# A change to a kernel

A Trainium2 kernel in raw Bass. Each change is traced through the code before it is run; then its result is given, and at the end why.

## The inputs

From the reference program:

~~~python
kernel_name = 'mk_seq_preln_d1_jaxref_r8_66da82'
_drawn_inputs = setup_inputs
def setup_inputs(seed: int=0):
    np.random.seed(seed)
    _w = jnp.asarray
    def _L0_attn_setup():
        import jax, jax.numpy as jnp
        import numpy as np
        key = jax.random.key(seed)
        ks = jax.random.split(key, 6)
        Bsz, S, H, N = (4, 512, 128, 32)
        return {'x': jax.random.normal(ks[0], (Bsz, S, H), jnp.float32), 'A': jax.random.normal(ks[1], (N, N), jnp.float32) * 0.01, 'Bm': jax.random.normal(ks[2], (N, N), jnp.float32) * 0.01, 'C': jax.random.normal(ks[3], (H, N), jnp.float32) * 0.01, 'D': jnp.full((H,), 0.01, jnp.float32), 'W_in': jax.random.normal(ks[4], (N, H), jnp.float32) / np.sqrt(H).astype(np.float32), 'b_in': jnp.zeros((N,), jnp.float32)}
    _L0_attn_in = _L0_attn_setup()
    def _L0_ffn_setup():
        import jax, jax.numpy as jnp
        import numpy as np
        D_MODEL = 128
        NUM_EXPERTS = 8
        HIDDEN = 512
        TOP_K = 2
        key = jax.random.key(seed)
        ks = jax.random.split(key, 6)
        x = jax.random.normal(ks[0], (2, 128, D_MODEL), dtype=jnp.float32)
        gate_w = jax.random.normal(ks[1], (NUM_EXPERTS, D_MODEL), dtype=jnp.float32) * (1.0 / np.sqrt(D_MODEL))
        w1 = jax.random.normal(ks[2], (NUM_EXPERTS, HIDDEN, D_MODEL), dtype=jnp.float32) * (1.0 / np.sqrt(D_MODEL))
        b1 = jax.random.normal(ks[3], (NUM_EXPERTS, HIDDEN), dtype=jnp.float32) * 0.01
        w2 = jax.random.normal(ks[4], (NUM_EXPERTS, D_MODEL, HIDDEN), dtype=jnp.float32) * (1.0 / np.sqrt(HIDDEN))
        b2 = jax.random.normal(ks[5], (NUM_EXPERTS, D_MODEL), dtype=jnp.float32) * 0.01
        return {'x': x, 'gate_w': gate_w, 'w1': w1, 'b1': b1, 'w2': w2, 'b2': b2}
    _L0_ffn_in = _L0_ffn_setup()
    _d = {'L0_attn_x': _L0_attn_in['x'], 'L0_attn_A': _L0_attn_in['A'], 'L0_attn_Bm': _L0_attn_in['Bm'], 'L0_attn_C': _L0_attn_in['C'], 'L0_attn_D': _L0_attn_in['D'], 'L0_attn_W_in': _L0_attn_in['W_in'], 'L0_attn_b_in': _L0_attn_in['b_in'], 'L0_ffn_gate_w': _L0_ffn_in['gate_w'], 'L0_ffn_w1': _L0_ffn_in['w1'], 'L0_ffn_b1': _L0_ffn_in['b1'], 'L0_ffn_w2': _L0_ffn_in['w2'], 'L0_ffn_b2': _L0_ffn_in['b2']}
    _x0 = _d['L0_attn_x']
    _d['L0_attn_x'] = jax.random.normal(jax.random.fold_in(jax.random.key(seed), 1), (16, 256, 128), dtype=_x0.dtype)
    del _x0
    return _d
def setup_inputs(seed=0):
    import zlib
    import numpy as np
    out = dict(_drawn_inputs(seed))
    spreads = {'L0_attn_D': (0.009999999776482582, 0.6), 'L0_attn_b_in': (0.0, 0.8)}
    factors = {'L0_attn_A': 8.0,
     'L0_attn_Bm': 3.528,
     'L0_attn_C': 3.329,
     'L0_attn_W_in': 3.179,
     'L0_ffn_b1': 8.0,
     'L0_ffn_b2': 8.0}
    for name, (base, spread) in spreads.items():
        noise = np.random.default_rng([zlib.crc32(name.encode()), seed]).standard_normal(out[name].shape)
        drawn = base * np.exp(spread * noise) if base else spread * noise
        out[name] = jnp.asarray(drawn.astype(out[name].dtype))
    for name, factor in factors.items():
        out[name] = (out[name] * factor).astype(out[name].dtype)
    return out
~~~

## The kernel

This version passes the check below. Lines that stand in the diff are not repeated here, as marked.

~~~python
import concourse.bass as bass
from concourse import mybir
from contextlib import ExitStack
FP32 = mybir.dt.float32
ALU = mybir.AluOpType
ACT = mybir.ActivationFunctionType
AX = mybir.AxisListType
P = 128
D = 128
N = 32
J = 4
TILES = 8
COLS = TILES * J
SEQ_CHUNKS = 64
SEQS = 2
G = 4
GT = TILES // G
DOUBLINGS = 6
E = 8
# ... lines 20 to 26 stand in the diff
            return ctx.enter_context(nc.sbuf_tensor(name, shape, dt))
        def sem(name):
            return ctx.enter_context(nc.semaphore(name))
        bank = [ctx.enter_context(nc.psum_tensor(f"bank{k}", [P, 512], FP32)) for k in range(8)]
        x_sb = sb("x_sb", [P, TILES, J, D])
        A_sb = sb("A_sb", [N, N])
        AT_sb = sb("AT_sb", [N, N])
        BmT_sb = sb("BmT_sb", [N, N])
        Bm_sb = sb("Bm_sb", [N, N])
        CT_sb = sb("CT_sb", [N, D])
        Win_sb = sb("Win_sb", [N, D])
# ... lines 38 to 50 stand in the diff
        sq = sb("sq", [N, DOUBLINGS, 2, N])
        sqrep = sb("sqrep", [N, DOUBLINGS, G, N])
        bd = sb("bd", [P, DOUBLINGS, P])
        Gst = sb("Gst", [D, (2 * J - 1) * N])
        Msum = sb("Msum", [N, J, N])
        v0 = sb("v0", [N, 1])
        BA = sb("BA", [N, P])
        hbias = sb("hbias", [P, 1])
        bdC = sb("bdC", [P, J, D])
        Rc = sb("Rc", [P, J, D])
        stats = sb("stats", [P, COLS, 6])
        mean = sb("mean", [P, COLS])
        var = sb("var", [P, COLS])
# ... lines 64 to 87 stand in the diff
        s_v = sem("s_v")
        s_a = sem("s_a")
        s_set = sem("s_set")
        s_st = sem("s_st")
        s_var = sem("s_var")
        s_sd = sem("s_sd")
        s_xh = sem("s_xh")
        s_T = sem("s_T")
        s_xhT = sem("s_xhT")
        s_H = sem("s_H")
        s_hloc = sem("s_hloc")
        s_e = sem("s_e")
        s_sc = sem("s_sc")
        s_car = sem("s_car")
        s_y = sem("s_y")
        s_x2 = sem("s_x2")
        s_xd = sem("s_xd")
        s_T2 = sem("s_T2")
        s_xhT2 = sem("s_xhT2")
# ... lines 107 to 152 stand in the diff
                    pool.wait_ge(s_x[h], 16)
# ... lines 154 to 166 stand in the diff
                act.wait_ge(s_var, layer + 1)
                nc.scalar.activation(sd[:, :], var[:, :], ACT.Sqrt).then_inc(s_sd, 1)
            root(0)
            with act.Fori(0, TILES) as i:
                act.wait_ge(s_T, i + 1)
                nc.scalar.activation(xhT[:, i, :, :], bank[0][:, :], ACT.Identity).then_inc(s_xhT, 1)
                act.wait_ge(s_H, i + 1)
                nc.scalar.activation(hloc[:, i, :], bank[1][:, 0:P], ACT.Identity,
                                     bias=hbias[:, :]).then_inc(s_hloc, 1)
            root(1)
            with act.Fori(0, TILES) as i:
# ... lines 178 to 196 stand in the diff
            def link(ins):
                chain[0] += 1
                ins.then_inc(s_v, 1)
                dve.wait_ge(s_v, chain[0])
            nc.vector.memset(Gst[:], 0.0)
# ... lines 202 to 208 stand in the diff
            nc.vector.tensor_copy(ATpow[:, 1, :], AT_sb[:, :]).then_inc(s_set, 1)
            S = bank[7]
            dve.wait_ge(s_pe, 1)
            nc.vector.tensor_copy(v0[:, :], bank[5][0:N, 0:1])
            for k in range(2, J + 1):
                dve.wait_ge(s_pe, k)
                nc.vector.tensor_copy(Apow[:, k, :], S[0:N, 0:N])
                nc.vector.tensor_copy(ATpow[:, k, :], S[0:N, N:2 * N]).then_inc(s_set, 1)
            link(nc.vector.tensor_copy(sq[:, 0, :, :].rearrange("n a m -> n (a m)"), S[0:N, 0:2 * N]))
            for k in range(J + 1):
                nc.vector.tensor_copy(ATrep[:, k, :, :], ATpow[:, k, :].unsqueeze(1).to_broadcast([N, G, N]))
            nc.vector.tensor_copy(Msum[:, 0, :], Apow[:, 0, :])
            link(nc.vector.tensor_tensor(Msum[:, 1, :], Apow[:, 0, :], Apow[:, 1, :], ALU.add))
            link(nc.vector.tensor_tensor(Msum[:, 2, :], Msum[:, 1, :], Apow[:, 2, :], ALU.add))
            nc.vector.tensor_tensor(Msum[:, 3, :], Msum[:, 2, :], Apow[:, 3, :], ALU.add).then_inc(s_set, 1)
            for k in range(DOUBLINGS):
                nc.vector.tensor_copy(sqrep[:, k, :, :],
                                      sq[:, k, 1, :].unsqueeze(1).to_broadcast([N, G, N])).then_inc(s_set, 1)
                dve.wait_ge(s_pe, J + 1 + k)
                if k < DOUBLINGS - 1:
                    nc.vector.tensor_copy(sq[:, k + 1, :, :].rearrange("n a m -> n (a m)"), S[0:N, 0:2 * N])
                for g in range(G):
                    last = nc.vector.tensor_copy(bd[N * g:N * g + N, k, N * g:N * g + N],
                                                 S[N * g:N * g + N, 2 * N:3 * N])
                if k < DOUBLINGS - 1:
                    link(last)
                else:
                    last.then_inc(s_set, 1)
            dve.wait_ge(s_pe, J + 1 + DOUBLINGS)
            nc.vector.tensor_copy(BA[:, :], S[0:N, 0:P]).then_inc(s_set, 1)
            dve.wait_ge(s_pe, J + 2 + DOUBLINGS)
            nc.vector.tensor_copy(Gst[:, (J - 1) * N:(2 * J - 1) * N], S[:, 0:J * N])
            nc.vector.tensor_copy(hbias[:, :], S[:, J * N:J * N + 1]).then_inc(s_set, 1)
            dve.wait_ge(s_pe, J + 3 + DOUBLINGS)
            nc.vector.tensor_copy(Rc[:, :, :].rearrange("n j d -> n (j d)"), bank[6][:, :]).then_inc(s_set, 1)
            def statistics(i, src):
                for j in range(J):
                    last = nc.vector.bn_stats(stats[:, bass.ds(J * i + j, 1), :].rearrange("p a s -> p (a s)"),
                                              src[:, i, j, :])
                last.then_inc(s_st, 1)
            def moments(layer):
                dve.wait_ge(s_st, TILES * (layer + 1))
                nc.vector.tensor_tensor(mean[:, :], stats[:, :, 1], stats[:, :, 4], ALU.add)
                nc.vector.tensor_tensor(tn[:, :], stats[:, :, 1], stats[:, :, 4], ALU.subtract)
                link(nc.vector.tensor_tensor(var[:, :], stats[:, :, 2], stats[:, :, 5], ALU.add))
                nc.vector.tensor_scalar(mean[:, :], mean[:, :], 0.5, None, ALU.mult)
                link(nc.vector.tensor_tensor(tn[:, :], tn[:, :], tn[:, :], ALU.mult))
                link(nc.vector.tensor_scalar(tn[:, :], tn[:, :], 0.25, EPS, ALU.mult, ALU.add))
                nc.vector.scalar_tensor_tensor(var[:, :], var[:, :], 1.0 / D, tn[:, :],
                                               ALU.mult, ALU.add).then_inc(s_var, 1)
                dve.wait_ge(s_sd, layer + 1)
                link(nc.vector.reciprocal(rs[:, :], sd[:, :]))
                link(nc.vector.tensor_tensor(tn[:, :], rs[:, :], rs[:, :], ALU.mult))
                link(nc.vector.tensor_tensor(tn[:, :], tn[:, :], var[:, :], ALU.mult))
                link(nc.vector.tensor_scalar(tn[:, :], tn[:, :], -0.5, 1.5, ALU.mult, ALU.add))
# ... lines 264 to 270 stand in the diff
            for h in range(2):
                dve.wait_ge(s_x[h], 16)
            with dve.Fori(0, TILES) as i:
                statistics(i, x_sb)
            moments(0)
            with dve.Fori(0, TILES) as i:
                normalise(i, x_sb)
            dve.wait_ge(s_hloc, TILES)
            for g in range(G):
                last = nc.vector.tensor_copy(
                    ebuf[N * g:N * g + N, :, 1:],
                    hloc[P - N:P, GT * g:GT * g + GT, :].rearrange("n t (s c) -> n (t s) c", s=SEQS))
            last.then_inc(s_e, 1)
            for k in range(DOUBLINGS):
                step = 1 << k
                dve.wait_ge(s_sc, k + 1)
                dve.wait_ge(s_e, k + 1)
                nc.vector.tensor_tensor(
                    ebuf[:, :, 1 + step:], ebuf[:, :, 1 + step:],
                    bank[2][:, 0:GT * P].rearrange("n (s c) -> n s c", c=SEQ_CHUNKS)[:, :, 0:SEQ_CHUNKS - step],
                    ALU.add).then_inc(s_e, 1)
            dve.wait_ge(s_e, DOUBLINGS + 1)
            nc.vector.tensor_copy(cbuf[:, :, :].rearrange("n t (s c) -> n (t s) c", s=SEQS),
                                  ebuf[:, :, 0:SEQ_CHUNKS]).then_inc(s_car, 1)
            dve.wait_ge(s_xd, TILES)
            for i in range(TILES):
                dve.wait_ge(s_y, i + 1)
                x_tile = x_sb[:, i, :, :].rearrange("q j d -> q (j d)")
                nc.vector.tensor_tensor(x_tile, x_tile, bank[i % 2][:, :], ALU.add).then_inc(s_x2, 1)
                dve.wait_ge(s_x2, i + 1)
                statistics(i, x_sb)
# ... lines 302 to 354 stand in the diff
                pe.wait_ge(s_set, k - 1)
                mm(S[0:N, 0:N], AT_sb[:, :], Apow[:, k - 1, :], start=True, stop=True)
                mm(S[0:N, N:2 * N], A_sb[:, :], ATpow[:, k - 1, :], start=True, stop=True).then_inc(s_pe, 1)
            for k in range(DOUBLINGS):
                pe.wait_ge(s_set, J + 2 + k)
                mm(S[0:N, 0:N], sq[:, k, 1, :], sq[:, k, 0, :], start=True, stop=True)
                mm(S[0:N, N:2 * N], sq[:, k, 0, :], sq[:, k, 1, :], start=True, stop=True)
                mm(S[:, 2 * N:3 * N], sqrep[:, k, :, :].rearrange("n g m -> n (g m)"), ident[0:N, 0:N],
                   start=True, stop=True).then_inc(s_pe, 1)
            base = J + 1 + DOUBLINGS
            pe.wait_ge(s_set, base + 1)
            mm(S[0:N, 0:P], Bm_sb[:, :], Apow[:, 0:J, :].rearrange("n j m -> n (j m)"),
               start=True, stop=True).then_inc(s_pe, 1)
            pe.wait_ge(s_set, base + 2)
            mm(S[:, 0:P], Win_sb[:, :], BA[:, :], start=True, stop=True)
            mm(S[:, P:P + 1], Msum[:, :, :].rearrange("n j m -> n (j m)"), v0[:, :],
               start=True, stop=True).then_inc(s_pe, 1)
            for j in range(J):
                last = mm(bank[6][:, j * D:j * D + D], ATrep[:, j + 1, :, :].rearrange("n g m -> n (g m)"),
                          CT_sb[:, :], start=True, stop=True)
            last.then_inc(s_pe, 1)
            pe.wait_ge(s_set, base + 4)
# ... lines 377 to 383 stand in the diff
                    last = mm(bank[1][:, 0:P], Gst[:, (J - 1 - j) * N:(2 * J - 1 - j) * N], xhT[:, i, j, :],
                              start=(j == 0), stop=(j == J - 1))
                last.then_inc(s_H, 1)
            for k in range(DOUBLINGS):
                pe.wait_ge(s_e, k + 1)
                mm(bank[2][:, 0:GT * P].rearrange("n (s c) -> n s c", c=SEQ_CHUNKS), bd[:, k, :], ebuf[:, :, 1:],
                   start=True, stop=True).then_inc(s_sc, 1)
            pe.wait_ge(s_car, 1)
            for i in range(TILES):
                g = i // GT
                if i >= 2:
                    pe.wait_ge(s_x2, i - 1)
                mm(bank[i % 2][:, :], hloc[:, i, :], bdC[:, :, :].rearrange("n j d -> n (j d)"),
                   start=True, stop=False)
                mm(bank[i % 2][:, :], cbuf[N * g:N * g + N, i % GT, :],
                   Rc[N * g:N * g + N, :, :].rearrange("n j d -> n (j d)"), start=False, stop=True).then_inc(s_y, 1)
            pe.wait_ge(s_x2, TILES)
# ... lines 401 to 440 stand in the diff
    import concourse.bacc as bacc
    from concourse.bass_utils import run_bass_kernel_spmd
    a = [np.asarray(v) for v in (L0_attn_x, L0_attn_A, L0_attn_Bm, L0_attn_C, L0_attn_D, L0_attn_W_in, L0_attn_b_in,
                                 L0_ffn_gate_w, L0_ffn_w1, L0_ffn_b1, L0_ffn_w2, L0_ffn_b2)]
    x, A, Bm, C, Dv, W_in, b_in, gate_w, w1, b1, w2, b2 = a
# ... lines 446 to 462 stand in the diff
~~~

## The check

Each version is built for the chip and then run in the instruction-level simulator with its race detector on. The run must end, and the outputs must be finite and agree with the reference within bounds. A version can fail by a data race, a semaphore race, a deadlock, NaN or inf, wrong values, a read of memory that it has not written, or a refusal by the build. The simulator fills memory that was never written with NaN and refuses most reads of bytes that still belong to an earlier tile.

## Change 1, to the kernel above

~~~diff
--- before.py
+++ after.py
@@ -20,7 +20,21 @@
 HID = 512
 HC = HID // P
 EPS = 1e-5
-def build(nc, x, A, AT, BmT, Bm, CT, Dv, W_in, b_in, gateT, w1T, b1, w2T, b2, out):
+TOKENS = TILES * J * P
+TOP = 2
+B = 2 * P
+UB = B // P
+NB = (TOP * TOKENS + E * (B - 1)) // B
+NU = NB * UB
+ROW = D + E
+WST = HID + HC * D + HC + 1
+RING = 4
+LOOPED = (NB - RING + 1) // RING * RING
+HALF = TOKENS // 2
+FP16 = mybir.dt.float16
+BF16 = mybir.dt.bfloat16
+I32 = mybir.dt.int32
+def build(nc, x, A, AT, BmT, Bm, CT, Dv, W_in, b_in, gateT, wall, xg, out):
     ctx = ExitStack()
     with ctx:
         def sb(name, shape, dt=FP32):
@@ -38,13 +52,19 @@
         bin_sb = sb("bin_sb", [N, 1])
         Dbc = sb("Dbc", [P, D])
         gateT_sb = sb("gateT_sb", [D, E])
-        w1_sb = sb("w1_sb", [D, E, HID])
-        b1_sb = sb("b1_sb", [P, E * HC])
-        w2_sb = sb("w2_sb", [P, E, HC, D])
-        b2_sb = sb("b2_sb", [D, E])
+        w_sb = sb("w_sb", [P, E, WST])
         ident = sb("ident", [P, P])
-        esel = sb("esel", [E, E, P])
         eiota = sb("eiota", [P, COLS, E])
+        lower = sb("lower", [P, P], BF16)
+        ones = sb("ones", [P, P], BF16)
+        restart = sb("restart", [P, E, COLS])
+        steps = sb("steps", [P, E, TOKENS // B])
+        biota = sb("biota", [1, NB, E])
+        riota = sb("riota", [P, P], FP16)
+        uiota = sb("uiota", [P, NU], FP16)
+        code = sb("code", [P, TOP * COLS])
+        spare = sb("spare", [P, NB, UB])
+        zrow = sb("zrow", [P, ROW])
         Apow = sb("Apow", [N, J + 1, N])
         ATpow = sb("ATpow", [N, J + 1, N])
         ATrep = sb("ATrep", [N, J + 1, G, N])
@@ -64,24 +84,43 @@
         sd = sb("sd", [P, COLS])
         rs = sb("rs", [P, COLS])
         tn = sb("tn", [P, COLS])
-        xh = sb("xh", [P, TILES, J, D])
+        xh = sb("xh", [P, TILES, J, ROW])
         xhT = sb("xhT", [D, TILES, J, P])
         hloc = sb("hloc", [P, TILES, P])
         ebuf = sb("ebuf", [P, GT * SEQS, SEQ_CHUNKS + 1])
         cbuf = sb("cbuf", [P, GT, P])
         lg = sb("lg", [P, COLS, E])
-        comb = sb("comb", [P, COLS, E])
-        tmp = sb("tmp", [P, 4, COLS, E])
+        ex = sb("ex", [P, COLS, E])
+        pr = sb("pr", [P, COLS, E])
+        oh = sb("oh", [P, TOP, COLS, E])
+        both = sb("both", [P, COLS, E], BF16)
         r1 = sb("r1", [P, 6, COLS])
-        combT = sb("combT", [E, TILES, J * P])
-        hsb = sb("hsb", [P, HC, 512])
-        bcs = sb("bcs", [P, 512])
-        tt = sb("tt", [P, 512])
-        acc = sb("acc", [P, 512])
+        tot = sb("tot", [P, E, COLS])
+        upto = sb("upto", [P, E, COLS])
+        cmp_ = sb("cmp_", [P, E, TOKENS // B])
+        nblk = sb("nblk", [P, E])
+        cum = sb("cum", [P, E])
+        first = sb("first", [P, E])
+        bcmp = sb("bcmp", [1, NB, E])
+        bexp = sb("bexp", [1, NB])
+        bexp_i = sb("bexp_i", [1, NB], I32)
+        slot = sb("slot", [P, TOP * COLS])
+        slot_i = sb("slot_i", [P, 3, TOP * COLS], I32)
+        s_in = sb("s_in", [P, 2, TOP * COLS])
+        R = sb("R", [P, TOP * COLS, P], FP16)
+        O = sb("O", [P, TOP * COLS, NU], FP16)
+        dc = sb("dc", [P, 2, NU])
+        idx = sb("idx", [P, NU], I32)
+        xr = sb("xr", [P, RING, UB, ROW])
+        xgT = sb("xgT", [D, 2, B])
+        wst = sb("wst", [P, 2, WST])
+        hsb = sb("hsb", [P, HC, B])
+        yT = sb("yT", [D, B])
+        ys = sb("ys", [P, 2, UB, D])
         s_small = sem("s_small")
         s_x = [sem(f"s_x{i}") for i in range(2)]
-        s_w1 = sem("s_w1")
-        s_w2 = sem("s_w2")
+        s_w = sem("s_w")
+        s_const = sem("s_const")
         s_id = sem("s_id")
         s_pool = sem("s_pool")
         s_pe = sem("s_pe")
@@ -107,46 +146,85 @@
         s_g = sem("s_g")
         s_exp = sem("s_exp")
         s_lgm = sem("s_lgm")
-        s_cT = sem("s_cT")
-        s_cTs = sem("s_cTs")
+        s_zero = sem("s_zero")
+        s_both = sem("s_both")
+        s_rank = sem("s_rank")
+        s_share = sem("s_share")
+        s_res = sem("s_res")
+        s_rows = sem("s_rows")
+        s_RO = sem("s_RO")
+        s_idx = sem("s_idx")
+        s_be = sem("s_be")
+        s_dec = sem("s_dec")
+        s_gat = [sem(f"s_gat{k}") for k in range(RING)]
+        s_tx = sem("s_tx")
+        s_xgT = sem("s_xgT")
+        s_wst = sem("s_wst")
         s_up = sem("s_up")
         s_h = sem("s_h")
-        s_bc = sem("s_bc")
-        s_bcs = sem("s_bcs")
         s_dn = sem("s_dn")
-        s_free = sem("s_free")
-        s_add = sem("s_add")
-        s_oT = sem("s_oT")
-        s_yo = sem("s_yo")
-        s_out = sem("s_out")
+        s_yT = sem("s_yT")
+        s_ot = sem("s_ot")
+        s_ys = sem("s_ys")
+        s_sca = [sem(f"s_sca{k}") for k in range(2)]
         block = ctx.enter_context(nc.Block())
         x_v = x.rearrange("(i q j) d -> i q (j d)", q=P, j=J)
-        out_v = out.rearrange("(i q j) d -> i q (j d)", q=P, j=J)
-        SMALL = 11 + G
+        out_v = out[0:TOKENS, :].rearrange("(i q j) d -> i q (j d)", q=P, j=J)
+        xg_v = xg[0:TOKENS, :].rearrange("(i q j) w -> i q j w", q=P, j=J)
+        CONSTS = 3 + 6 + 2 * TOP + 2
+        SMALL = 9 + G
+        def scattered(k, turn=0):
+            return 16 * UB * (turn * (RING // 2) + k // 2 + 2)
         @block.sync
         def _(sp):
             for h in range(2):
                 sp.dma_start(x_sb[:, 4 * h:4 * h + 4, :, :].rearrange("q i j d -> q i (j d)"),
                              x_v[4 * h:4 * h + 4].rearrange("i q n -> q i n")).then_inc(s_x[h], 16)
-            sp.dma_start(w1_sb[:, :, :], w1T).then_inc(s_w1, 16)
-            sp.dma_start(w2_sb[:, :, :, :], w2T).then_inc(s_w2, 16)
+            sp.dma_start(w_sb[:, :, :], wall).then_inc(s_w, 16)
             with sp.Fori(0, TILES) as i:
-                sp.wait_ge(s_yo, i + 1)
+                sp.wait_ge(s_x2, i + 1)
                 sp.dma_start(out_v[bass.ds(i, 1)].rearrange("a q n -> q (a n)"),
-                             x_sb[:, bass.ds(i, 1), :, :].rearrange("q a j d -> q (a j d)")).then_inc(s_out, 16)
-            sp.wait_ge(s_out, 16 * TILES)
+                             x_sb[:, bass.ds(i, 1), :, :].rearrange("q a j d -> q (a j d)")).then_inc(s_res, 16)
+            with sp.Fori(0, TILES) as i:
+                sp.wait_ge(s_xh, TILES + i + 1)
+                sp.dma_start(xg_v[bass.ds(i, 1), :, :, 0:D].rearrange("a q j d -> q (a j) d"),
+                             xh[:, bass.ds(i, 1), :, 0:D].rearrange("q a j d -> q (a j) d")).then_inc(s_rows, 16)
+            sp.wait_ge(s_share, 1)
+            for i in range(TILES):
+                sp.dma_start(xg_v[i, :, :, D:ROW], xh[:, i, :, D:ROW]).then_inc(s_rows, 16)
         @block.gpsimd
         def _(pool):
             nc.gpsimd.memset(ident[:], 0.0).then_inc(s_id, 1)
-            nc.gpsimd.memset(esel[:], 1.0).then_inc(s_id, 1)
             nc.gpsimd.memset(bdC[:], 0.0).then_inc(s_id, 1)
-            pool.wait_ge(s_id, 3)
+            pool.wait_ge(s_id, 2)
             nc.gpsimd.affine_select(out=ident[:], in_=ident[:], compare_op=ALU.not_equal, fill=1.0, base=0,
                                     pattern=[[-1, P]], channel_multiplier=1).then_inc(s_pool, 1)
-            nc.gpsimd.affine_select(out=esel[:], in_=esel[:], compare_op=ALU.is_equal, fill=0.0, base=0,
-                                    pattern=[[-1, E], [0, P]], channel_multiplier=1).then_inc(s_pool, 1)
-            nc.gpsimd.iota(eiota[:], [[0, COLS], [-1, E]], base=E, channel_multiplier=0,
-                           allow_small_or_imprecise_dtypes=True).then_inc(s_pool, 1)
+            nc.gpsimd.memset(zrow[:], 0.0).then_inc(s_zero, 1)
+            pool.wait_ge(s_zero, 1)
+            for u in range(UB):
+                past = TOKENS + P * u
+                nc.gpsimd.dma_start(out[past:past + P, :], zrow[:, 0:D]).then_inc(s_sca[0], 16)
+                nc.gpsimd.dma_start(xg[past:past + P, :], zrow[:, :]).then_inc(s_sca[1], 16)
+            nc.gpsimd.memset(ones[:], 1.0).then_inc(s_const, 1)
+            nc.gpsimd.memset(lower[:], 1.0).then_inc(s_const, 1)
+            nc.gpsimd.memset(restart[:], 1.0).then_inc(s_const, 1)
+            def count(dst, pattern, base=0, q=0):
+                nc.gpsimd.iota(dst, pattern, base=base, channel_multiplier=q,
+                               allow_small_or_imprecise_dtypes=True).then_inc(s_const, 1)
+            count(eiota[:], [[0, COLS], [-1, E]], base=E)
+            count(steps[:], [[0, E], [B, TOKENS // B]])
+            count(biota[:], [[1, NB], [0, E]])
+            count(riota[:], [[1, P]])
+            count(uiota[:], [[1, NU]])
+            for m in range(2 * TOP):
+                count(code[:, m * COLS // 2:(m + 1) * COLS // 2], [[J * P, TILES // 2], [1, J]],
+                      base=1 if m % 2 else -HALF, q=J)
+            count(spare[:], [[0, NB], [P, UB]], base=TOKENS - HALF, q=1)
+            pool.wait_ge(s_const, 3)
+            nc.gpsimd.affine_select(out=lower[:], in_=lower[:], compare_op=ALU.is_gt, fill=0.0, base=0,
+                                    pattern=[[1, P]], channel_multiplier=-1).then_inc(s_const, 1)
+            nc.gpsimd.affine_select(out=restart[:], in_=restart[:], compare_op=ALU.not_equal, fill=0.0, base=0,
+                                    pattern=[[0, E], [1, COLS]], channel_multiplier=0).then_inc(s_const, 1)
             pool.wait_ge(s_small, 16 * SMALL)
             with pool.Fori(0, TILES) as i:
                 for h in range(2):
@@ -154,13 +232,41 @@
                 pool.wait_ge(s_xh, i + 1)
                 nc.gpsimd.tensor_tensor(x_sb[:, i, :, :], x_sb[:, i, :, :],
                                         Dbc[:, :].unsqueeze(1).to_broadcast([P, J, D]), ALU.add).then_inc(s_xd, 1)
+            def gather(b):
+                if b >= RING:
+                    pool.wait_ge(s_ys, b - RING + 1)
+                for u in range(UB):
+                    nc.gpsimd.indirect_dma_start(
+                        out=xr[:, b % RING, u, :], out_offset=None, in_=xg,
+                        in_offset=bass.IndirectOffsetOnAxis(ap=idx[:, UB * b + u:UB * b + u + 1], axis=0),
+                    ).then_inc(s_gat[b % RING], 16)
+            def scatter(b):
+                pool.wait_ge(s_ys, b + 1)
+                pool.wait_ge(s_sca[(b + 1) % 2], scattered(b - 1))
+                for u in range(UB):
+                    nc.gpsimd.indirect_dma_start(
+                        out=out, in_=ys[:, b % 2, u, :], in_offset=None, compute_op=ALU.add,
+                        out_offset=bass.IndirectOffsetOnAxis(ap=idx[:, UB * b + u:UB * b + u + 1], axis=0),
+                    ).then_inc(s_sca[b % 2], 16)
+            pool.wait_ge(s_dec, 1)
+            pool.wait_ge(s_rows, 16 * 2 * TILES)
+            pool.wait_ge(s_sca[1], 16 * UB)
+            for b in range(RING - 1):
+                gather(b)
+            pool.wait_ge(s_res, 16 * TILES)
+            for b in range(NB):
+                if b + RING - 1 < NB:
+                    gather(b + RING - 1)
+                scatter(b)
+            for b in (NB - 2, NB - 1):
+                pool.wait_ge(s_sca[b % 2], scattered(b))
         @block.scalar
         def _(act):
             for dst, src in ((A_sb, A), (AT_sb, AT), (BmT_sb, BmT), (Bm_sb, Bm), (CT_sb, CT), (Win_sb, W_in),
-                             (bin_sb, b_in), (gateT_sb, gateT), (b1_sb, b1), (b2_sb, b2)):
+                             (bin_sb, b_in), (gateT_sb, gateT)):
                 act.dma_start(dst[:, :], src).then_inc(s_small, 16)
             act.dma_start(Dbc[:, :], Dv.rearrange("(a d) -> a d", a=1).to_broadcast([P, D])).then_inc(s_small, 16)
-            act.wait_ge(s_id, 3)
+            act.wait_ge(s_id, 2)
             for g in range(G):
                 act.dma_start(bdC[N * g:N * g + N, g, :], CT).then_inc(s_small, 16)
             def root(layer):
@@ -178,19 +284,36 @@
                 act.wait_ge(s_T2, i + 1)
                 nc.scalar.activation(xhT[:, i, :, :], bank[0][:, :], ACT.Identity).then_inc(s_xhT2, 1)
             act.wait_ge(s_lgm, 1)
-            nc.scalar.activation(tmp[:, 1, :, :], tmp[:, 0, :, :], ACT.Exp).then_inc(s_exp, 1)
-            with act.Fori(0, TILES) as i:
-                act.wait_ge(s_cT, i + 1)
-                nc.scalar.activation(combT[:, i, :], bank[0][0:E, :], ACT.Identity).then_inc(s_cTs, 1)
-            with act.Fori(0, TILES) as i:
-                for e in range(E):
-                    act.wait_ge(s_bc, E * i + e + 1)
-                    act.wait_ge(s_free, E * i + e + 1)
-                    nc.scalar.activation(bcs[:, :], bank[4][:, :], ACT.Identity).then_inc(s_bcs, 1)
-                    for c in range(HC):
-                        act.wait_ge(s_up, HC * (E * i + e) + c + 1)
-                        nc.scalar.activation(hsb[:, c, :], bank[c][:, :], ACT.Relu,
-                                             bias=b1_sb[:, HC * e + c:HC * e + c + 1]).then_inc(s_h, 1)
+            nc.scalar.activation(ex[:, :, :], lg[:, :, :], ACT.Exp).then_inc(s_exp, 1)
+            def stage(b, k):
+                e = nc.scalar.value_load(bexp_i[0:1, bass.ds(b, 1)], min_val=0, max_val=E - 1)
+                nc.scalar.activation(wst[:, k % 2, :], w_sb[:, bass.ds(e, 1), :].rearrange("p a n -> p (a n)"),
+                                     ACT.Identity).then_inc(s_wst, 1)
+            def hidden(b, k):
+                for c in range(HC):
+                    act.wait_ge(s_up, HC * b + c + 1)
+                    nc.scalar.activation(hsb[:, c, :], bank[c][:, 0:B], ACT.Relu,
+                                         bias=wst[:, k % 2, WST - 1 - HC + c:WST - HC + c]).then_inc(s_h, 1)
+            act.wait_ge(s_w, 16)
+            act.wait_ge(s_be, 1)
+            stage(0, 0)
+            stage(1, 1)
+            act.wait_ge(s_wst, 2)
+            hidden(0, 0)
+            with act.Fori(0, LOOPED // RING) as turn:
+                for k in range(RING):
+                    b = RING * turn + k
+                    hidden(b + 1, k + 1)
+                    act.wait_ge(s_yT, b + 1)
+                    stage(b + 2, k)
+                    act.wait_ge(s_wst, b + 3)
+            for b in range(LOOPED, NB):
+                if b + 1 < NB:
+                    hidden(b + 1, b + 1)
+                if b + 2 < NB:
+                    act.wait_ge(s_yT, b + 1)
+                    stage(b + 2, b)
+                    act.wait_ge(s_wst, b + 3)
         @block.vector
         def _(dve):
             chain = [0]
@@ -202,7 +325,7 @@
             nc.vector.memset(bd[:], 0.0)
             link(nc.vector.memset(ebuf[:], 0.0))
             dve.wait_ge(s_small, 16 * SMALL)
-            dve.wait_ge(s_pool, 3)
+            dve.wait_ge(s_pool, 1)
             nc.vector.tensor_copy(Apow[:, 0, :], ident[0:N, 0:N])
             nc.vector.tensor_copy(ATpow[:, 0, :], ident[0:N, 0:N])
             nc.vector.tensor_copy(Apow[:, 1, :], A_sb[:, :])
@@ -264,7 +387,7 @@
                 link(nc.vector.tensor_tensor(rs[:, :], rs[:, :], tn[:, :], ALU.mult))
             def normalise(i, src):
                 for j in range(J):
-                    last = nc.vector.tensor_scalar(xh[:, i, j, :], src[:, i, j, :],
+                    last = nc.vector.tensor_scalar(xh[:, i, j, 0:D], src[:, i, j, :],
                                                    mean[:, bass.ds(J * i + j, 1)], rs[:, bass.ds(J * i + j, 1)],
                                                    ALU.subtract, ALU.mult)
                 last.then_inc(s_xh, 1)
@@ -302,53 +425,112 @@
             moments(1)
             with dve.Fori(0, TILES) as i:
                 normalise(i, x_sb)
+            dve.wait_ge(s_const, CONSTS)
             dve.wait_ge(s_g, 1)
-            l, ex, pr, oh = tmp[:, 0, :, :], tmp[:, 1, :, :], tmp[:, 2, :, :], tmp[:, 3, :, :]
-            def wide(a):
-                return a.unsqueeze(2).to_broadcast([P, COLS, E])
+            def wide(a, n=E):
+                return a.unsqueeze(2).to_broadcast([P, a.shape[1], n])
             G3 = bank[5][:, 0:COLS * E].rearrange("p (t e) -> p t e", e=E)
-            link(nc.vector.tensor_copy(lg[:, :, :], G3))
-            link(nc.vector.tensor_reduce(r1[:, 0, :], lg[:, :, :], AX.X, ALU.max))
-            nc.vector.tensor_tensor(l, lg[:, :, :], wide(r1[:, 0, :]), ALU.subtract).then_inc(s_lgm, 1)
+            link(nc.vector.tensor_reduce(r1[:, 0, :], G3, AX.X, ALU.max))
+            nc.vector.tensor_tensor(lg[:, :, :], G3, wide(r1[:, 0, :]), ALU.subtract).then_inc(s_lgm, 1)
             dve.wait_ge(s_lgm, 1)
-            link(nc.vector.scalar_tensor_tensor(pr, l, 0.0, eiota[:, :, :], ALU.is_equal, ALU.mult))
-            link(nc.vector.tensor_reduce(r1[:, 1, :], pr, AX.X, ALU.max))
-            link(nc.vector.tensor_tensor(oh, eiota[:, :, :], wide(r1[:, 1, :]), ALU.is_equal))
-            link(nc.vector.scalar_tensor_tensor(pr, oh, -3e38, l, ALU.mult, ALU.add))
-            link(nc.vector.tensor_reduce(r1[:, 2, :], pr, AX.X, ALU.max))
-            link(nc.vector.tensor_tensor(pr, pr, wide(r1[:, 2, :]), ALU.is_equal))
-            link(nc.vector.tensor_tensor(pr, pr, eiota[:, :, :], ALU.mult))
-            link(nc.vector.tensor_reduce(r1[:, 3, :], pr, AX.X, ALU.max))
-            link(nc.vector.tensor_tensor(pr, eiota[:, :, :], wide(r1[:, 3, :]), ALU.is_equal))
-            link(nc.vector.tensor_tensor(oh, oh, pr, ALU.add))
+            link(nc.vector.scalar_tensor_tensor(pr[:, :, :], lg[:, :, :], 0.0, eiota[:, :, :],
+                                                ALU.is_equal, ALU.mult))
+            link(nc.vector.tensor_reduce(r1[:, 1, :], pr[:, :, :], AX.X, ALU.max))
+            link(nc.vector.tensor_tensor(oh[:, 0, :, :], eiota[:, :, :], wide(r1[:, 1, :]), ALU.is_equal))
+            link(nc.vector.scalar_tensor_tensor(pr[:, :, :], oh[:, 0, :, :], -3e38, lg[:, :, :], ALU.mult, ALU.add))
+            link(nc.vector.tensor_reduce(r1[:, 2, :], pr[:, :, :], AX.X, ALU.max))
+            link(nc.vector.tensor_tensor(pr[:, :, :], pr[:, :, :], wide(r1[:, 2, :]), ALU.is_equal))
+            link(nc.vector.tensor_tensor(pr[:, :, :], pr[:, :, :], eiota[:, :, :], ALU.mult))
+            link(nc.vector.tensor_reduce(r1[:, 3, :], pr[:, :, :], AX.X, ALU.max))
+            link(nc.vector.tensor_tensor(oh[:, 1, :, :], eiota[:, :, :], wide(r1[:, 3, :]), ALU.is_equal))
+            nc.vector.tensor_tensor(both[:, :, :], oh[:, 0, :, :], oh[:, 1, :, :], ALU.add).then_inc(s_both, 1)
             dve.wait_ge(s_exp, 1)
-            link(nc.vector.tensor_reduce(r1[:, 4, :], ex, AX.X, ALU.add))
+            link(nc.vector.tensor_reduce(r1[:, 4, :], ex[:, :, :], AX.X, ALU.add))
             link(nc.vector.reciprocal(r1[:, 4, :], r1[:, 4, :]))
-            link(nc.vector.tensor_tensor(pr, ex, wide(r1[:, 4, :]), ALU.mult))
-            link(nc.vector.tensor_tensor(pr, pr, oh, ALU.mult))
-            link(nc.vector.tensor_reduce(r1[:, 4, :], pr, AX.X, ALU.add))
+            dve.wait_ge(s_both, 1)
+            link(nc.vector.tensor_tensor(pr[:, :, :], ex[:, :, :], wide(r1[:, 4, :]), ALU.mult))
+            link(nc.vector.tensor_tensor(pr[:, :, :], pr[:, :, :], both[:, :, :], ALU.mult))
+            link(nc.vector.tensor_reduce(r1[:, 4, :], pr[:, :, :], AX.X, ALU.add))
             link(nc.vector.reciprocal(r1[:, 4, :], r1[:, 4, :]))
-            nc.vector.tensor_tensor(comb[:, :, :], pr, wide(r1[:, 4, :]), ALU.mult).then_inc(s_free, 1)
-            with dve.Fori(0, TILES) as i:
-                for e in range(E):
-                    if e >= 2:
-                        dve.wait_ge(s_add, (E - 1) * i + e - 1)
-                    dve.wait_ge(s_bcs, E * i + e + 1)
-                    dve.wait_ge(s_dn, E * i + e + 1)
-                    nc.vector.scalar_tensor_tensor((tt if e else acc)[:, :], bank[5][:, :], b2_sb[:, e:e + 1],
-                                                   bcs[:, :], ALU.add, ALU.mult).then_inc(s_free, 1)
-                    if e:
-                        dve.wait_ge(s_free, E * i + e + 2)
-                        nc.vector.tensor_tensor(acc[:, :], acc[:, :], tt[:, :], ALU.add).then_inc(s_add, 1)
-                dve.wait_ge(s_oT, i + 1)
-                x_tile = x_sb[:, bass.ds(i, 1), :, :].rearrange("q a j d -> q (a j d)")
-                nc.vector.tensor_tensor(x_tile, x_tile, bank[6][:, :], ALU.add).then_inc(s_yo, 1)
+            nc.vector.tensor_tensor(xh[:, :, :, D:ROW].rearrange("q i j e -> q (i j) e"), pr[:, :, :],
+                                    wide(r1[:, 4, :]), ALU.mult).then_inc(s_share, 1)
+            dve.wait_ge(s_rank, 1)
+            link(nc.vector.tensor_copy(tot[:, :, :], bank[7][:, 0:COLS * E].rearrange("p (t e) -> p e t", e=E)))
+            link(nc.vector.tensor_tensor_scan(upto[:, :, :].rearrange("p e t -> p (e t)"),
+                                              restart[:, :, :].rearrange("p e t -> p (e t)"),
+                                              tot[:, :, :].rearrange("p e t -> p (e t)"), 0.0, ALU.mult, ALU.add))
+            nc.vector.tensor_tensor(tot[:, :, :], upto[:, :, :], tot[:, :, :], ALU.subtract)
+            link(nc.vector.tensor_tensor(cmp_[:, :, :], wide(upto[:, :, COLS - 1], TOKENS // B), steps[:, :, :],
+                                         ALU.is_gt))
+            link(nc.vector.tensor_reduce(nblk[:, :], cmp_[:, :, :], AX.X, ALU.add))
+            link(nc.vector.tensor_tensor_scan(cum[:, :], ones[:, 0:E], nblk[:, :], 0.0, ALU.mult, ALU.add))
+            link(nc.vector.tensor_tensor(first[:, :], cum[:, :], nblk[:, :], ALU.subtract))
+            nc.vector.tensor_tensor(bcmp[:, :, :], biota[:, :, :], cum[0:1, :].unsqueeze(1).to_broadcast([1, NB, E]),
+                                    ALU.is_ge)
+            link(nc.vector.scalar_tensor_tensor(tot[:, :, :], wide(first[:, :], COLS), float(B), tot[:, :, :],
+                                                ALU.mult, ALU.add))
+            link(nc.vector.tensor_reduce(bexp[:, :], bcmp[:, :, :], AX.X, ALU.add))
+            nc.vector.tensor_scalar(bexp_i[:, :], bexp[:, :], float(E - 1), None, ALU.min).then_inc(s_be, 1)
+            link(nc.vector.tensor_tensor(lg[:, :, :], bank[6][:, 0:COLS * E].rearrange("p (t e) -> p t e", e=E),
+                                         tot[:, :, :].rearrange("p e t -> p t e"), ALU.add))
+            for k in range(TOP):
+                link(nc.vector.tensor_tensor(oh[:, k, :, :], oh[:, k, :, :], lg[:, :, :], ALU.mult))
+            link(nc.vector.tensor_reduce(slot[:, :], oh[:, :, :, :].rearrange("p k t e -> p (k t) e"), AX.X, ALU.add))
+            link(nc.vector.tensor_copy(slot_i[:, 0, :], slot[:, :]))
+            nc.vector.tensor_scalar(slot_i[:, 1, :], slot_i[:, 0, :], P - 1, None, ALU.bitwise_and)
+            link(nc.vector.tensor_scalar(slot_i[:, 2, :], slot_i[:, 0, :], P.bit_length() - 1, None,
+                                         ALU.logical_shift_right))
+            link(nc.vector.tensor_copy(s_in[:, :, :], slot_i[:, 1:3, :]))
+            with dve.Fori(0, TOP * COLS // 8) as t:
+                for m in range(8):
+                    n = 8 * t + m
+                    nc.vector.tensor_scalar(R[:, bass.ds(n, 1), :].rearrange("p a r -> p (a r)"), riota[:, :],
+                                            s_in[:, 0, bass.ds(n, 1)], None, ALU.is_equal)
+                    last = nc.vector.tensor_scalar(O[:, bass.ds(n, 1), :].rearrange("p a u -> p (a u)"), uiota[:, :],
+                                                   s_in[:, 1, bass.ds(n, 1)], code[:, bass.ds(n, 1)],
+                                                   ALU.is_equal, ALU.mult)
+                last.then_inc(s_RO, 1)
+            dve.wait_ge(s_idx, 1)
+            a = bank[4][:, 0:NU]
+            nc.vector.scalar_tensor_tensor(dc[:, 1, :], a, 0.0, spare[:, :, :].rearrange("p b u -> p (b u)"),
+                                           ALU.is_equal, ALU.mult)
+            link(nc.vector.tensor_scalar(dc[:, 0, :], a, 0.0, -1.0, ALU.is_gt, ALU.mult))
+            link(nc.vector.scalar_tensor_tensor(dc[:, 0, :], a, float(HALF), dc[:, 0, :], ALU.add, ALU.add))
+            nc.vector.tensor_tensor(idx[:, :], dc[:, 0, :], dc[:, 1, :], ALU.add).then_inc(s_dec, 1)
+            def rows_in(b, k):
+                dve.wait_ge(s_tx, b + 1)
+                nc.vector.tensor_copy(xgT[:, k % 2, :], bank[6][:, 0:B]).then_inc(s_xgT, 1)
+            def rows_out(turn, k):
+                b = RING * turn + k
+                dve.wait_ge(s_dn, b + 1)
+                nc.vector.tensor_scalar(yT[:, :], bank[4][:, 0:B], wst[:, k % 2, WST - 1:WST], None,
+                                        ALU.add).then_inc(s_yT, 1)
+                e = nc.vector.value_load(bexp_i[0:1, bass.ds(b, 1)], min_val=0, max_val=E - 1)
+                dve.wait_ge(s_ot, b + 1)
+                dve.wait_ge(s_sca[k % 2], scattered(k - 2, turn))
+                for u in range(UB):
+                    last = nc.vector.tensor_scalar(ys[:, k % 2, u, :], bank[5][:, u * P:u * P + P],
+                                                   xr[:, k, u, bass.ds(e + D, 1)], None, ALU.mult)
+                last.then_inc(s_ys, 1)
+            dve.wait_ge(s_wst, 2)
+            rows_in(0, 0)
+            rows_in(1, 1)
+            with dve.Fori(0, LOOPED // RING) as turn:
+                for k in range(RING):
+                    b = RING * turn + k
+                    rows_out(turn, k)
+                    rows_in(b + 2, k)
+            for b in range(LOOPED, NB):
+                turn, k = b // RING, b % RING
+                rows_out(turn, k)
+                if b + 2 < NB:
+                    rows_in(b + 2, k)
         @block.tensor
         def _(pe):
             S = bank[7]
             mm = nc.tensor.matmul
             pe.wait_ge(s_small, 16 * SMALL)
-            pe.wait_ge(s_pool, 3)
+            pe.wait_ge(s_pool, 1)
             pe.wait_ge(s_set, 1)
             mm(bank[5][0:N, 0:1], BmT_sb[:, :], bin_sb[:, :], start=True, stop=True).then_inc(s_pe, 1)
             for k in range(2, J + 1):
@@ -377,7 +559,7 @@
             for i in range(TILES):
                 pe.wait_ge(s_xh, i + 1)
                 for j in range(J):
-                    last = nc.tensor.transpose(bank[0][:, j * P:j * P + P], xh[:, i, j, :], ident[:, :])
+                    last = nc.tensor.transpose(bank[0][:, j * P:j * P + P], xh[:, i, j, 0:D], ident[:, :])
                 last.then_inc(s_T, 1)
                 pe.wait_ge(s_xhT, i + 1)
                 for j in range(J):
@@ -401,40 +583,65 @@
             for i in range(TILES):
                 pe.wait_ge(s_xh, TILES + i + 1)
                 for j in range(J):
-                    last = nc.tensor.transpose(bank[0][:, j * P:j * P + P], xh[:, i, j, :], ident[:, :])
+                    last = nc.tensor.transpose(bank[0][:, j * P:j * P + P], xh[:, i, j, 0:D], ident[:, :])
                 last.then_inc(s_T2, 1)
                 pe.wait_ge(s_xhT2, i + 1)
                 for j in range(J):
                     c = (J * i + j) * E
                     last = mm(bank[5][:, c:c + E], xhT[:, i, j, :], gateT_sb[:, :], start=True, stop=True)
             last.then_inc(s_g, 1)
-            pe.wait_ge(s_free, 1)
-            for i in range(TILES):
-                if i:
-                    pe.wait_ge(s_cTs, i)
-                for j in range(J):
-                    last = nc.tensor.transpose(bank[0][0:E, j * P:j * P + P], comb[:, J * i + j, :], ident[:, :])
-                last.then_inc(s_cT, 1)
-            pe.wait_ge(s_cTs, TILES)
-            pe.wait_ge(s_w1, 16)
-            pe.wait_ge(s_w2, 16)
-            with pe.Fori(0, TILES) as i:
-                for e in range(E):
-                    mm(bank[4][:, :], esel[:, e, :], combT[:, bass.ds(i, 1), :].rearrange("e a n -> e (a n)"),
-                       start=True, stop=True).then_inc(s_bc, 1)
-                    for c in range(HC):
-                        mm(bank[c][:, :], w1_sb[:, e, c * P:c * P + P],
-                           xhT[:, bass.ds(i, 1), :, :].rearrange("d a j q -> d (a j q)"),
-                           start=True, stop=True).then_inc(s_up, 1)
-                    pe.wait_ge(s_free, E * i + e + 1)
-                    for c in range(HC):
-                        pe.wait_ge(s_h, HC * (E * i + e) + c + 1)
-                        last = mm(bank[5][:, :], w2_sb[:, e, c, :], hsb[:, c, :], start=(c == 0), stop=(c == HC - 1))
-                    last.then_inc(s_dn, 1)
-                pe.wait_ge(s_add, (E - 1) * i + E - 1)
-                for j in range(J):
-                    last = nc.tensor.transpose(bank[6][:, j * P:j * P + P], acc[:, j * P:j * P + P], ident[:, :])
-                last.then_inc(s_oT, 1)
+            pe.wait_ge(s_const, CONSTS)
+            pe.wait_ge(s_both, 1)
+            mm(bank[6][:, 0:COLS * E], lower[:, :], both[:, :, :].rearrange("p t e -> p (t e)"), start=True, stop=True)
+            mm(bank[7][:, 0:COLS * E], ones[:, :], both[:, :, :].rearrange("p t e -> p (t e)"),
+               start=True, stop=True).then_inc(s_rank, 1)
+            for n in range(TOP * COLS):
+                if n % 8 == 0:
+                    pe.wait_ge(s_RO, n // 8 + 1)
+                last = mm(bank[4][:, 0:NU], R[:, n, :], O[:, n, :], start=(n == 0), stop=(n == TOP * COLS - 1))
+            last.then_inc(s_idx, 1)
+            def rows_in(turn, k):
+                pe.wait_ge(s_gat[k], 16 * UB * (turn + 1))
+                for u in range(UB):
+                    last = nc.tensor.transpose(bank[6][:, u * P:u * P + P], xr[:, k, u, 0:D], ident[:, :])
+                last.then_inc(s_tx, 1)
+            def up(b, k):
+                pe.wait_ge(s_wst, b + 1)
+                pe.wait_ge(s_xgT, b + 1)
+                for c in range(HC):
+                    mm(bank[c][:, 0:B], wst[:, k % 2, c * P:c * P + P], xgT[:, k % 2, :],
+                       start=True, stop=True).then_inc(s_up, 1)
+            def down(b, k):
+                for c in range(HC):
+                    pe.wait_ge(s_h, HC * b + c + 1)
+                    last = mm(bank[4][:, 0:B], wst[:, k % 2, HID + c * D:HID + c * D + D], hsb[:, c, :],
+                              start=(c == 0), stop=(c == HC - 1))
+                last.then_inc(s_dn, 1)
+            def rows_out(b):
+                pe.wait_ge(s_yT, b + 1)
+                for u in range(UB):
+                    last = nc.tensor.transpose(bank[5][:, u * P:u * P + P], yT[:, u * P:u * P + P], ident[:, :])
+                last.then_inc(s_ot, 1)
+            rows_in(0, 0)
+            pe.wait_ge(s_xgT, 1)
+            rows_in(0, 1)
+            up(0, 0)
+            down(0, 0)
+            with pe.Fori(0, LOOPED // RING) as turn:
+                for k in range(RING):
+                    b = RING * turn + k
+                    up(b + 1, k + 1)
+                    rows_out(b)
+                    rows_in(turn + (k + 2) // RING, (k + 2) % RING)
+                    down(b + 1, k + 1)
+            for b in range(LOOPED, NB):
+                if b + 1 < NB:
+                    up(b + 1, b + 1)
+                rows_out(b)
+                if b + 2 < NB:
+                    rows_in((b + 2) // RING, (b + 2) % RING)
+                if b + 1 < NB:
+                    down(b + 1, b + 1)
 def kernel(L0_attn_x, L0_attn_A, L0_attn_Bm, L0_attn_C, L0_attn_D, L0_attn_W_in, L0_attn_b_in,
            L0_ffn_gate_w, L0_ffn_w1, L0_ffn_b1, L0_ffn_w2, L0_ffn_b2):
     import numpy as np
@@ -446,17 +653,17 @@
     laid = {
         "x": x.reshape(TILES * J * P, D), "A": A, "AT": A.T, "BmT": Bm.T, "Bm": Bm, "CT": C.T, "Dv": Dv,
         "W_in": W_in, "b_in": b_in.reshape(N, 1), "gateT": gate_w.T,
-        "w1T": w1.transpose(2, 0, 1),
-        "b1": b1.reshape(E, HC, P).transpose(2, 0, 1).reshape(P, E * HC),
-        "w2T": w2.transpose(0, 2, 1).reshape(E, HC, P, D).transpose(2, 0, 1, 3),
-        "b2": b2.T,
+        "wall": np.concatenate([w1.transpose(2, 0, 1),
+                                w2.transpose(0, 2, 1).reshape(E, HC, P, D).transpose(2, 0, 1, 3).reshape(P, E, HC * D),
+                                b1.reshape(E, HC, P).transpose(2, 0, 1), b2.T.reshape(D, E, 1)], axis=2),
     }
     laid = {k: np.ascontiguousarray(v) for k, v in laid.items()}
     nc = bacc.Bacc("TRN2", target_bir_lowering=False, num_devices=1)
     args = [nc.dram_tensor(k, v.shape, mybir.dt.float32, kind="ExternalInput").ap() for k, v in laid.items()]
     by = dict(zip(laid, args))
-    out = nc.dram_tensor("out", (TILES * J * P, D), mybir.dt.float32, kind="ExternalOutput").ap()
+    out = nc.dram_tensor("out", (TOKENS + B, D), mybir.dt.float32, kind="ExternalOutput").ap()
+    xg = nc.dram_tensor("xg", (TOKENS + B, ROW), mybir.dt.float32, kind="Internal").ap()
     build(nc, by["x"], by["A"], by["AT"], by["BmT"], by["Bm"], by["CT"], by["Dv"], by["W_in"], by["b_in"],
-          by["gateT"], by["w1T"], by["b1"], by["w2T"], by["b2"], out)
+          by["gateT"], by["wall"], xg, out)
     r = run_bass_kernel_spmd(nc, [laid], core_ids=[0])
-    return r.results[0]["out"].reshape(x.shape)
+    return r.results[0]["out"][0:TOKENS].reshape(x.shape)
~~~

### Trace

**Step 1. The diff, hunk by hunk.**
- Constants: TOKENS=4096, B=256, UB=2, NB=(8192+2040)//256=39, NU=78, ROW=136, WST=1029, RING=4, LOOPED=36, HALF=2048.
- Buffers: `w_sb` replaces the weight tiles. Routing tables, rings `xr`, `xgT`, `wst`, `ys`, and `R`, `O`, `idx` are new. `xh` rows widen to 136.
- Semaphores: the routing, ring and scatter sets are added.
- sync: residual rows go to `out`, rows and shares go to `xg`.
- gpsimd: constants, zero rows, gathers, accumulating scatters.
- scalar: Exp into `ex`, weight staging, Relu.
- vector: top-2, ranks, slots, index decode, block loop.
- tensor: rank matmuls (banks 6, 7), index matmul (bank 4), block loop (banks 0–6).
- Host: `wall`, a longer `out`, an internal `xg`.

**Step 2. Space and constants.** The large tiles are `w_sb` 32928 bytes, `xh` 17408, `x_sb`, `xhT` and `R` 16384 each, `O` 9984, `wst` 8232; the rest are a few KiB each. The total stays far below 208 KiB. `SMALL` is 8+1+4=13=9+G. `s_const` gets 3 memsets, 10 iotas and 2 selects: 15, and CONSTS=3+6+4+2=15. `s_id` now has two increments and both waits ask for 2; `s_pool` has one. `pool.wait_ge(s_const, 3)` follows 13 increments from one engine, of which the memsets are the first three issued and each select works in place on its own partitions, so it is met by the memsets.

**Step 3. Are ranks and blocks right?** `lower` keeps 1 where column minus partition is positive, so the matmul gives the count over earlier partitions. `ones` gives column totals. `restart` is 0 only at t=0, so the scan restarts per expert; `upto - tot` is the exclusive sum. `cmp_` compares with 0, 256, …, 3840, giving ceil(n/256). The sum of those is at most floor(10232/256)=39, so NB suffices. `bexp` counts `b >= cum[e]`, clipped to 7. Links stand before each dependent read; the unlinked writes of `tot` and `bcmp` precede a linked instruction on the same engine before they are read.

**Step 4. Can the fp16 code lose a token?** Token = 512i+4q+j. Columns for tiles 0–3 carry token−2048, so −2048..−1. Tiles 4–7 carry 1..2048. All are exact in fp16 and never 0. Decode: negative gives a+2048; positive gives a+2048−1; zero gives 2048+`spare`, with `spare`=2048+128u+q, hence 4096..4351. `out` and `xg` have 4352 rows. Row is slot&127 and unit slot>>7, matching `idx[:, UB*b+u]`. The 64 matmuls form one group in bank 4, one nonzero product per output at most.

**Step 5. Does `xg` hold all rows before gather(0)?** The sync queue issues 8 row DMAs and 8 share DMAs, 256 increments; `pool.wait_ge(s_rows, 16 * 2 * TILES)` asks for 256. Zero rows: two DMAs on `s_sca[1]`, 32, waited. Shares wait on `s_share`, written by the product into `xh[..., D:ROW]`. The row DMAs may still be reading columns 0:128 during that write; the bytes are disjoint. Spare rows have share 0 and add 0.

**Step 6. Scatter ordering.** The Trainium skill's DMA page says an accumulating DMA must wait for an earlier access of the same bytes, and that indices within one DMA must be unique. scatter(0) waits `s_sca[1]` ≥ scattered(−1)=32·(−1+2)=32. The zero fill of `out` is on `s_sca[0]`: who waits for it? `dve.wait_ge(s_sca[k % 2], scattered(k - 2, turn))` at b=0 is 32, before `s_ys`, which scatter(0) waits for. Residual rows: `pool.wait_ge(s_res, 16 * TILES)`. scatter(1) waits `s_sca[0]` ≥ 64; scatter(20) waits `s_sca[1]` ≥ 32·11=352, the fill plus ten odd blocks. Thus blocks are serial.
The two DMAs within a block stay in flight together. A block has one expert, so a token occurs once; spare rows differ in u and q. Real rows are disjoint. Whether the detector uses real indices or the full `out` extent is not shown; this remains as doubt. The tail waits cover blocks 37 and 38.

**Step 7. PSUM banks in the block loop.**
- Bank 6: PE's second `rows_in` follows `s_xgT` ≥ 1; `rows_in` for b+2 follows `up(b+1)`, which waited `s_xgT` ≥ b+2, so block b+1 has been copied out. The rank reads ended before `s_dec`, which precedes the gathers.
- Banks 0–3: `up(b+1)` follows `down(b)`, which waited for all four `s_h` of b.
- Bank 4: `down(b+1)` follows `rows_out(b)`, which waited `s_yT` ≥ b+1. The index read ended before `s_dec`.
- Bank 5: `rows_out(b)` waits `s_yT` ≥ b+1, which DVE raises after its `ys` reads of b−1. The logits were read long before.

**Step 8. SBUF rings.** `xgT[k%2]` for b+2 is written after `s_tx` ≥ b+3, behind `up(b)` in PE order. `wst[k%2]` for b+2 waits `s_yT` ≥ b+1, after both matmul stages and the b2 read of b. `hsb[c]` for b+1 waits the `s_up` of b+1, issued behind `down(b)`, and the tensor engine completes matmuls in order, as the skill's TensorE page states. `yT` for b+1 follows DVE's wait on `s_ot` ≥ b+1. `ys` waits scattered(b−2). `xr` slot: gather(b) waits `s_ys` ≥ b−3, after the share read of b−4; the next increment of that `s_gat` cannot come earlier. PE's `s_gat` wait at b=4 asks 64, two blocks of 32.

**Step 9. Deadlock?** At b=0 PE needs `s_wst` 2 and `s_xgT` 2, both given by the prologues. DVE gives `s_yT` 1 from `s_dn` 1, PE gives `s_ot` 1, Pool scatters. At b=20 PE needs gather(22), issued by Pool before scatter(19) and needing `s_ys` 19: satisfied. At b=35 PE does up(36), rows_in(37), down(36); the tail covers 37 and 38. ACT stages 37 in the loop and 38 at b=36; DVE's `rows_in(38)` is at b=36. Counts agree.

**Step 10. Operands and `value_load`.** DVE reads `bexp_i` without waiting `s_be`; later links complete behind that write on the same engine, and `s_wst` ≥ 2 follows ACT's `act.wait_ge(s_be, 1)`. That wait closes it. `e + D` lies in 128..135, inside ROW. Each DVE instruction has at most one PSUM input; GpSimd touches no PSUM. The bf16 `both` and `ones` hold only 0 and 1. The two pointer scalars of `O` are both fp32. The sliced `code` iota has 16 elements for pattern 4×4; a shape check could still object. Old `esel`, `comb`, `tmp` and `acc` uses are all removed. `lg` is overwritten after `s_exp`.

**Step 11. Forecast.** No fault was found that is certain. The riskiest access is the accumulating scatter into `out`; `pool.wait_ge(s_sca[(b + 1) % 2], scattered(b - 1))` closes it between blocks, and unique rows close it within one. The remaining doubt is a conservative race report on the two scatters of a block, then a build check on an indirect or register operand. The expected result is a pass.

Verdict before the run: it passes the check (chance of passing: 77 in 100).

### Result

The version passed the check.

## Why change 1 passed

A near version deadlocked:

~~~text
DeadlockException: Deadlock detected!
simulate(): machine quiescent with 18 timeline(s) still parked — deadlock:
  core 0 I-1704: parked on SemWait { wait: SyncWait { sync_type: semaphore, id: 106, ant_name: Some("s_pool"), wait_mode: sem_ge_imm, wait_value: Some(3), wait_reg: None }, receive_overhead_ns: 12 }
  core 0 I-2246: parked on SemWait { wait: SyncWait { sync_type: semaphore, id: 123, ant_name: Some("s_x2"), wait_mode: sem_ge_reg, wait_value: None, wait_reg: Some("SP_tmp_60") }, receive_overhead_ns: 0 }
[cut]
~~~

From that version to this one (the hunks that bear on the fault; 10 others are left out):

~~~diff
--- before.py
+++ after.py
@@ -327,5 +326,5 @@
             link(nc.vector.memset(ebuf[:], 0.0))
             dve.wait_ge(s_small, 16 * SMALL)
-            dve.wait_ge(s_pool, 3)
+            dve.wait_ge(s_pool, 1)
             nc.vector.tensor_copy(Apow[:, 0, :], ident[0:N, 0:N])
             nc.vector.tensor_copy(ATpow[:, 0, :], ident[0:N, 0:N])
@@ -541,5 +531,5 @@
             mm = nc.tensor.matmul
             pe.wait_ge(s_small, 16 * SMALL)
-            pe.wait_ge(s_pool, 3)
+            pe.wait_ge(s_pool, 1)
             pe.wait_ge(s_set, 1)
             mm(bank[5][0:N, 0:1], BmT_sb[:, :], bin_sb[:, :], start=True, stop=True).then_inc(s_pe, 1)
~~~

Rule, from the code and the message: a `wait_ge` ends only if the increments left in the program reach its value. The kernel before change 1 raised `s_pool` three times: the `ident` select, the `esel` select and the `eiota` iota. Three then satisfied `wait_ge(s_pool, 3)`. Change 1 deletes the `esel` select and moves `eiota` into `count`, which raises `s_const`. Only the `ident` select still raises `s_pool`, so it ends at 1.

This version keeps both waits within reach: `dve.wait_ge(s_pool, 1)` and `pe.wait_ge(s_pool, 1)`. `ident` is still ordered before its readers, and `dve.wait_ge(s_const, CONSTS)`, with 15 increments, covers `eiota`.

The near version left both waits at 3. Its message shows I-1704 parked on `s_pool` with `wait_value: Some(3)`. It does not name that instruction's engine; the lines leave the vector or the tensor queue, and both would stop. I-2246, on `s_x2`, is likely a consequence: the sync queue's residual stores need vector additions that lie behind the stuck wait. The list is cut, so the other parked entries are unread. The near version with only these two waits corrected: not run.

On a chip. No chip run of this version is shown, and a pass in the simulator leaves that open.

The trace in hindsight. Step 2 came nearest the deciding place: "`s_pool` has one" is the right count, but the two waits that ask for 1 were not set beside it, though that was done for `s_id`. Step 9 then looked for a deadlock in the block loop alone. Recounted: 15 constant increments, 256 for `s_rows`, 352 for scatter(20) and 64 for `s_gat` at b=4 all hold. The pass settles, for the simulator and this builder, the doubts of steps 6, 10 and 11: no race was reported on the two scatters of a block, and the `code` iota and the indirect and register operands were accepted.

To carry over. When a change deletes or moves instructions that increment a semaphore, recount the increments that remain and compare them with every wait on that semaphore on every engine, setup waits included.
